# A change to a kernel

A Trainium2 kernel in Tile for eight cores. Each change is traced through the code before it is run; then its result is given, and at the end why.

## The inputs

From the reference program:

~~~python
kernel_name = 'mk_macaron_d1_jaxref_r4_e87e2b'
~~~

The reference program's inputs, by name, type and shape, before any split over the cores:

~~~text
L0_attn_x: bfloat16 [16, 512, 256]
L0_attn_Wq: bfloat16 [256, 1024]
L0_attn_bq: bfloat16 [1024]
L0_attn_Wkv: bfloat16 [256, 2048]
L0_attn_bkv: bfloat16 [2048]
L0_attn_Wo: bfloat16 [1024, 256]
L0_attn_bo: bfloat16 [256]
L0_ffn_slot_query: bfloat16 [1, 16, 256]
L0_ffn_d_Wq: bfloat16 [256, 256]
L0_ffn_d_Wk: bfloat16 [256, 256]
L0_ffn_d_Wv: bfloat16 [256, 256]
L0_ffn_d_Wo: bfloat16 [256, 256]
L0_ffn_d_bq: bfloat16 [256]
L0_ffn_d_bk: bfloat16 [256]
L0_ffn_d_bv: bfloat16 [256]
L0_ffn_d_bo: bfloat16 [256]
L0_ffn_c_Wq: bfloat16 [256, 256]
L0_ffn_c_Wk: bfloat16 [256, 256]
L0_ffn_c_Wv: bfloat16 [256, 256]
L0_ffn_c_Wo: bfloat16 [256, 256]
L0_ffn_c_bq: bfloat16 [256]
L0_ffn_c_bk: bfloat16 [256]
L0_ffn_c_bv: bfloat16 [256]
L0_ffn_c_bo: bfloat16 [256]
L0_ffn_e_ln_g: bfloat16 [16, 256]
L0_ffn_e_ln_b: bfloat16 [16, 256]
L0_ffn_e_W1: bfloat16 [16, 256, 1024]
L0_ffn_e_b1: bfloat16 [16, 1024]
L0_ffn_e_Wg: bfloat16 [16, 256, 1024]
L0_ffn_e_bg: bfloat16 [16, 1024]
L0_ffn_e_W2: bfloat16 [16, 1024, 256]
L0_ffn_e_b2: bfloat16 [16, 256]
~~~

## The kernel

This version passes the check below. Parts that the changes do not touch are left out, as marked.

~~~python
import contextlib
import numpy as np
import ml_dtypes
import concourse.bass as bass
from concourse import mybir
from concourse.replica_groups import get_cc_xor_peer_info
F32 = mybir.dt.float32
BF16 = mybir.dt.bfloat16
F16 = mybir.dt.float16
ACT = mybir.ActivationFunctionType
ALU = mybir.AluOpType
AX = mybir.AxisListType
GROUPS = [list(range(8))]
EXP_SET = "natural_log_exp_and_others"
ALL8 = ("core_a", "core_b", "hbm")
def input_shard_spec():
    spec = {"L0_attn_x": (ALL8, None, None)}
    for n, nd in (("ln_g", 2), ("ln_b", 2), ("W1", 3), ("b1", 2), ("Wg", 3), ("bg", 2), ("W2", 3), ("b2", 2)):
        spec["L0_ffn_e_" + n] = (ALL8,) + (None,) * (nd - 1)
    return spec
C_ID, C_NEG, C_BDM, C_SEL, C_FIRST = np.cumsum([0, 128, 128, 8, 16]).tolist()
C_BS, C_OBD, C_EX, C_CAUS, C_COS, C_SIN, C_END = np.cumsum([C_FIRST, 512, 128, 1024, 128, 512, 512]).tolist()
# ... lines 23 to 41 left out
class Bank:
    def __init__(self, tc):
        self.tc, self.first = tc, None
    def mm(self, out, lhsT, rhs, stop=False):
        nc = self.tc.nc
        i = nc.tensor.matmul(out, lhsT=lhsT, rhs=rhs, start=self.first is None, stop=stop, skip_group_check=True)
        if self.first is None:
            self.first = i
        else:
            self.tc.add_manual_dep(
                i.ins, self.first.ins.name,
                mybir.DependencyInfo(mybir.DependencyClass.NoSync, mybir.DependencyReason.DATA),
                reason="bank clear first",
            )
        return i
def kernel(tc, ins, outs):
    nc = tc.nc
    out = outs[0]
    I = {k[3:]: v.ap() if hasattr(v, "ap") and callable(v.ap) else v for k, v in ins.items()}
    consts_d = nc.inline_tensor(_consts(), name="consts")
    with tc.sbuf_pool(name="w", bufs=1) as W, tc.sbuf_pool(name="a", bufs=1) as A, \
            tc.sbuf_pool(name="tl", bufs=2) as TL, tc.sbuf_pool(name="t", bufs=1) as T, \
            tc.psum_pool(name="ps", bufs=2) as PS:
        def big():
            return PS.tile([128, 2, 512], F32, name="s", bufs=2)
        def otile():
            return PS.tile([128, 2, 512], F32, name="o", bufs=1)
        def gt(shape, dt=F32):
            return PS.tile(shape, dt, name="g", bufs=2)
        def bank():
            return Bank(tc)
        first = contextlib.ExitStack()
        HP = first.enter_context(tc.sbuf_pool(name="hp", bufs=1, reuse_waits="tile"))
        nc.scalar.preload_act_table_set(EXP_SET)
        x0 = [A.tile([128, 4, 256], BF16, name="x0_%d" % b) for b in range(2)]
        xd = I["attn_x"].rearrange("b (t p) d -> p b t d", p=128)
        cst = W.tile([128, C_END], BF16, name="cst")
        def load2(name, cols, eng, pool=W):
            t = pool.tile([128, 2, cols], BF16, name="w_" + name)
            eng.dma_start(out=t[:], in_=I[name].rearrange("(k p) n -> p k n", p=128))
            return t
        R_DQ, R_DV, R_DBO, R_N1 = 0, 2, 4, 6
        R_G, R_B, R_B2, R_CQ, R_CK, R_CV, R_BQ, R_BK, R_BV, R_N = (6 + np.cumsum([0, 4, 4, 4, 2, 2, 2, 8, 8, 8])).tolist()
        stg1 = A.tile([R_N1, 128], BF16, name="stg1")
        stg = A.tile([R_N - R_N1, 128], BF16, name="stg")
        cols = lambda nm: I[nm].rearrange("(r c) -> r c", c=128)
        ecols = lambda nm: I[nm].rearrange("e (r c) -> (e r) c", c=128)
        SY = nc.sync
# ... lines 90 to 92 left out
        slot = A.tile([16, 256], BF16, name="slot")
# ... lines 94 to 106 left out
        eb = W.tile([32, 128], BF16, name="eb")
# ... lines 108 to 110 left out
        eW1 = W.tile([128, 2, 2, 1024], BF16, name="eW1")
        eWg = W.tile([128, 2, 2, 1024], BF16, name="eWg")
        eW2 = W.tile([128, 2, 8, 256], BF16, name="eW2")
        SY.dma_start(out=eW1[:], in_=I["ffn_e_W1"].rearrange("e (k p) f -> p e k f", p=128))
        SY.dma_start(out=eWg[:], in_=I["ffn_e_Wg"].rearrange("e (k p) f -> p e k f", p=128))
        cbo = A.tile([128, 256], BF16, name="cbo")
# ... lines 117 to 123 left out
        wqk = W.tile([128, 2, 2, 1024], BF16, name="wqk")
        SY.dma_start(out=wqk[:, 0], in_=I["attn_Wq"].rearrange("(k p) n -> p k n", p=128))
        SY.dma_start(out=wqk[:, 1], in_=wkv[:, :, 0:1024])
        aWv = W.tile([128, 2, 1024], BF16, name="aWv")
        SY.dma_start(out=aWv[:], in_=wkv[:, :, 1024:2048])
        aWo = W.tile([128, 8, 256], BF16, name="aWo")
        SY.dma_start(out=aWo[:], in_=I["attn_Wo"].rearrange("(k p) n -> p k n", p=128))
        abo = A.tile([128, 256], BF16, name="abo")
# ... lines 132 to 142 left out
        ident16 = W.tile([128, 128], F16, name="ident16")
        ident32 = W.tile([128, 128], F32, name="ident32")
        sel32 = W.tile([128, 16], F32, name="sel32")
# ... lines 146 to 148 left out
        epst = W.tile([128, 1], F32, name="epst")
        nc.vector.memset(epst[:], 1e-5)
        onet = W.tile([128, 1], F32, name="onet")
        nc.vector.memset(onet[:], 1.0)
        mean32 = W.tile([128, 128], F32, name="mean32")
        nc.vector.memset(mean32[:], 1.0 / 256.0)
        def split(pool, name, src, hp, eng=None, **kw):
            hi = pool.tile(list(src.shape), F16, name=name + "h", **kw)
            (eng or nc.vector.tensor_copy)(out=hi[:], in_=src)
            if not hp:
                return [hi]
            lo = pool.tile(list(src.shape), F16, name=name + "l", **kw)
            nc.vector.tensor_tensor(out=lo[:], in0=src, in1=hi[:], op=ALU.subtract)
            return [hi, lo]
        def terms(a, b):
            return [(x, y) for i, x in enumerate(a) for j, y in enumerate(b) if i + j < 2]
        def rstd_of(var_ap, n, name):
            ln = TL.tile([128, n], F32, name="ln" + name)
            p = var_ap.shape[0]
            nc.scalar.activation(out=ln[0:p], in_=var_ap, func=ACT.Ln, bias=epst[0:p, :])
            rs = TL.tile([128, n], F32, name="rs" + name)
            nc.scalar.activation(out=rs[0:p], in_=ln[0:p], func=ACT.Exp, scale=-0.5)
            return rs
        def layernorm_T(x, xnT, hp, pool=TL, ps=gt):
            dt = F32 if hp else xnT[0].dtype
            xn = pool.tile([128, 4, 256], dt, name="xn%d" % hp, bufs=1)
            tl = {}
            def stats():
                st = TL.tile([128, 4, 6], F32, name="st")
                mv = tl["mv"] = TL.tile([128, 4, 2], F32, name="mv")
                for t in range(4):
                    nc.vector.bn_stats(out=st[:, t, :], in_=x[:, t, :])
                for t in range(4):
                    nc.vector.bn_aggr(out=mv[:, t, :], in_=st[:, t, :])
            def scale():
                mv = tl["mv"]
                rs = rstd_of(mv[:, :, 1], 4, "a")
                nb = TL.tile([128, 4], F32, name="nb")
                nc.vector.scalar_tensor_tensor(out=nb[:], in0=mv[:, :, 0], scalar=-1.0, in1=rs[:], op0=ALU.mult, op1=ALU.mult)
                for t in range(4):
                    if t % 2 == 0:
                        nc.scalar.activation(out=xn[:, t, :], in_=x[:, t, :], func=ACT.Identity,
                                             bias=nb[:, t:t + 1], scale=rs[:, t:t + 1])
                    else:
                        nc.vector.tensor_scalar(out=xn[:, t, :], in0=x[:, t, :], scalar1=rs[:, t:t + 1],
                                                scalar2=nb[:, t:t + 1], op0=ALU.mult, op1=ALU.add)
# ... lines 195 to 210 left out
            def stats_scale():
                stats()
                scale()
            return [(stats, scale) if hp and pool is not TL else stats_scale, turn]
        def exchange(dst, src):
            with tc.collective(replica_groups=GROUPS, shared_outs=[dst], sems=1) as cc:
                (recv,) = cc.sems
                inc = cc.remote_dma_broadcast_einops(dst, src, remote_sem=recv, rearrange="R p S f -> S p R f")
                cc.wait_inc(recv, inc, acquire=[dst])
        B2 = range(2)
        def halves(f):
            return [lambda: f(0), lambda: f(1)]
        def go(*fs):
            for f in fs:
                if isinstance(f, (list, tuple)):
                    go(*f)
                else:
                    f()
        F = {}
        def names(fs, ns):
            flat = []
            def walk(x):
                for f in x:
                    walk(f) if isinstance(f, (list, tuple)) else flat.append(f)
            walk(fs)
            F.update(zip(ns.split(), flat, strict=True))
        def order(text):
            for n in text.split():
                F[n]()
        def first_attention(x, b, xnT, hp, pool, VdL, S, ps=gt):
            np_ = 2 if hp else 1
            dAp = dA[:np_]
            mx = T.tile([128, 2], F16, name="mx", bufs=2)
            PT = [(T, pool)[n].tile([128, 4, 256], F16, name="PT%d" % n, bufs=2) for n in range(np_)]
            U = T.tile([128, 2, 128], F32, name="U", bufs=2)
            tl = {}
            attn = S["attn"] = T.tile([128, 2, 16], F32 if hp else F16, name="attn%d" % hp, bufs=2)
            def peak():
                for i in range(2):
                    sp = ps([128, 512])
                    for k in range(2):
                        nc.tensor.matmul(sp[:], lhsT=dA[0][:, k, i * 128:(i + 1) * 128], rhs=xnT[0][:, k, :],
                                         start=k == 0, stop=k == 1)
                    nc.vector.tensor_reduce(out=mx[:, i:i + 1], in_=sp[:], axis=AX.X, op=ALU.max)
# ... lines 255 to 269 left out
            def weigh(t2):
                sb_ = tl[t2] = ps([128, 512])
                bk = bank()
                for tt in range(2):
                    t = t2 * 2 + tt
                    o_ = sb_[:, tt * 256:(tt + 1) * 256]
                    for k in range(2):
                        for xp_, ap_ in terms(xnT, dAp):
                            bk.mm(o_, xp_[:, k, t * 128:(t + 1) * 128], ap_[:, k, :])
                    for i in range(2):
                        bk.mm(o_[:, i * 128:(i + 1) * 128], mx[:, i:i + 1].broadcast_to([128, 128]), negI, stop=i == 1)
            def weights(t2):
                src = tl[t2][:].rearrange("p (t c) -> p t c", t=2)
                ts_ = slice(2 * t2, 2 * t2 + 2)
                if hp:
                    P32 = pool.tile([128, 2, 256], F32, name="P32", bufs=2)
                    nc.scalar.activation(out=P32[:], in_=src, func=ACT.Exp)
                    nc.scalar.copy(out=PT[0][:, ts_], in_=P32[:])
                    nc.vector.tensor_tensor(out=PT[1][:, ts_], in0=P32[:], in1=PT[0][:, ts_], op=ALU.subtract)
                else:
                    nc.scalar.activation(out=PT[0][:, ts_], in_=src, func=ACT.Exp)
            def mix():
                op = ps([128, 2, 129])
                rr = T.tile([128, 2], F32, name="rr", bufs=2)
# ... lines 294 to 307 left out
            def gather_heads():
                ap_ = ps([128, 2, 16])
                for i in range(2):
                    nc.tensor.matmul(ap_[:, i, :], lhsT=U[:, i, :], rhs=sel32[:], start=True, stop=True)
                for i in range(2):
                    nc.vector.tensor_scalar(out=attn[:, i, :], in0=ap_[:, i, :], scalar1=bias[:, R_DV + i:R_DV + i + 1],
                                            scalar2=None, op0=ALU.add)
            return layernorm_T(x, xnT, hp, pool, ps) + [peak, values] + halves(weigh) + halves(weights) + [mix, gather_heads]
        def send_slots(S, hp, ps=gt):
# ... lines 317 to 324 left out
            o_s = T.tile([128, 8, 4], F32, name="o_s", bufs=2)
# ... lines 326 to 328 left out
            S["o_r"] = A.tile([128, 2, 8, 4], F32, name="o_r", bufs=2)
            exchange(S["o_r"][:, 0], o_s[:])
        def experts(S, hp, ps=gt):
# ... lines 332 to 334 left out
            def slot_stats():
                oo = S["o_r"]
                nc.vector.tensor_tensor(out=oo[:, 1], in0=oo[:, 0], in1=oo[:, 0], op=ALU.mult)
                stp = tl["st"] = gt([128, 2, 16])
                for k in range(2):
                    nc.tensor.matmul(stp[:].rearrange("p n (r e) -> p n r e", e=2), lhsT=mean32[:],
                                     rhs=oo[:].rearrange("p n r (k e) -> p n r k e", k=2)[:, :, :, k, :], start=k == 0, stop=k == 1)
            def slot_norm():
# ... lines 343 to 345 left out
                m2 = T.tile([128, 16], F32, name="m2")
                var = T.tile([128, 16], F32, name="var")
                lnv = T.tile([128, 16], F32, name="lnv")
                rs = T.tile([128, 16], F32, name="rsx")
                cg = T.tile([128, 8, 4], F32, name="cg")
                nc.scalar.activation(out=m2[:], in_=stp[:, 0, :], func=ACT.Square)
                nc.vector.tensor_tensor(out=var[:], in0=stp[:, 1, :], in1=m2[:], op=ALU.subtract)
                nc.scalar.activation(out=lnv[:], in_=var[:], func=ACT.Ln, bias=epst[:])
                nc.scalar.activation(out=rs[:], in_=lnv[:], func=ACT.Exp, scale=-0.5)
                spread = lambda a: a.rearrange("p (r e) -> p r e", e=2).unsqueeze(2).broadcast_to([128, 8, 2, 2])
                cgv = cg[:].rearrange("p r (k e) -> p r k e", k=2)
                nc.vector.tensor_tensor(out=cgv, in0=orv, in1=spread(stp[:, 0, :]), op=ALU.subtract)
                cgf = cg[:].rearrange("p r y -> p (r y)")
                nc.vector.tensor_tensor(out=cgf, in0=cgf, in1=flat(rep_["g"]), op=ALU.mult)
                nc.vector.tensor_tensor(out=cgv, in0=cgv, in1=spread(rs[:]), op=ALU.mult)
                hT = tl["hT"] = T.tile([128, np_, 8, 2, 2], F16, name="hT%d" % hp)
                hp_ = [hT[:, n].rearrange("p r k e -> p (r k e)") for n in range(np_)]
                if hp:
                    h32 = T.tile([128, 8, 4], F32, name="h32")
                    hf = h32[:].rearrange("p r y -> p (r y)")
                    nc.vector.tensor_tensor(out=hf, in0=cgf, in1=flat(rep_["b"]), op=ALU.add)
                    nc.vector.tensor_copy(out=hp_[0], in_=hf)
                    nc.vector.tensor_tensor(out=hp_[1], in0=hf, in1=hp_[0], op=ALU.subtract)
                else:
                    nc.vector.tensor_tensor(out=hp_[0], in0=cgf, in1=flat(rep_["b"]), op=ALU.add)
                obT = tl["obT"] = T.tile([128, 8, 4], F32, name="obT")
                nc.gpsimd.tensor_tensor(out=obT[:].rearrange("p r y -> p (r y)"), in0=o_r.rearrange("p r y -> p (r y)"),
                                        in1=flat(rep_["b2"]), op=ALU.add)
            def up():
                hT = tl["hT"]
                zp = tl["z"] = ps([128, 512 if hp else 256])
                zp = zp[:].rearrange("p (w e f n c) -> p w e f n c", w=2, e=2, f=8, n=np_)
                bk = bank()
                bk.mm(zp.rearrange("p w e f n c -> p (w e f) (n c)"), eb[:], bsel.rearrange("p (m c) -> p m c", c=16)[:, :, 0:8 * np_])
                for w, Wt in enumerate((eW1, eWg)):
                    for e in range(2):
                        for f in range(8):
                            for k in range(2):
                                bk.mm(zp[:, w, e, f], Wt[:, e, k, f * 128:(f + 1) * 128], hT[:, :, :, k, e], stop=k == 1)
            def silu():
                zp = tl["z"]
                if hp:
                    z = T.tile([128, 256], F32, name="z")
# ... lines 389 to 395 left out
                u = tl["u"] = T.tile([128, 2, 128], F32, name="u")
                uf = u[:].rearrange("p w c -> p (w c)")
                nc.scalar.activation(out=uf, in_=zf, func=ACT.Exp, scale=-1.0)
                nc.scalar.activation(out=uf, in_=uf, func=ACT.Ln, bias=onet[:])
                nc.scalar.activation(out=uf, in_=uf, func=ACT.Exp, scale=-1.0)
                tl["zf"] = zf
            def gate():
                u = tl["u"]
                uf = u[:].rearrange("p w c -> p (w c)")
                nc.vector.tensor_tensor(out=uf, in0=tl["zf"], in1=uf, op=ALU.mult)
                ug = tl["ug"] = T.tile([128, np_, 2, 8, 8], F16, name="ug%d" % hp)
                gf = [ug[:, n].rearrange("p e f c -> p (e f c)") for n in range(np_)]
                if hp:
                    ug32 = T.tile([128, 128], F32, name="ug32")
                    nc.vector.tensor_tensor(out=ug32[:], in0=u[:, 0, :], in1=u[:, 1, :], op=ALU.mult)
                    nc.vector.tensor_copy(out=gf[0], in_=ug32[:])
                    nc.vector.tensor_tensor(out=gf[1], in0=ug32[:], in1=gf[0], op=ALU.subtract)
                else:
                    nc.vector.tensor_tensor(out=gf[0], in0=u[:, 0, :], in1=u[:, 1, :], op=ALU.mult)
            def down():
                ug = tl["ug"]
# ... lines 417 to 422 left out
                y_s = T.tile([128, 8, 4], F32, name="y_s", bufs=2)
# ... lines 424 to 427 left out
                S["y_r"] = A.tile([128, 8, 4], F32, name="y_r", bufs=2)
                exchange(S["y_r"][:], y_s[:])
            return [slot_stats, slot_norm, up, silu, gate, down]
        def project_q(xnT, hp, S, ps=None):
            np_ = 2 if hp else 1
            qT = S["qT"] = [A.tile([128, 2, 512], F16, name="qT%d" % n, bufs=2) for n in range(np_)]
            qps = {}
            def mm(i):
                if ps is None and i == 0:
                    qps["t"] = otile()
                qp = qps[i] = ps([128, 512]) if ps else qps["t"][:, i, :]
                for k in range(2):
                    for n in range(np_):
                        nc.tensor.matmul(qp[:], lhsT=cWq[:, k, i * 128:(i + 1) * 128], rhs=xnT[n][:, k, :],
                                         start=k == 0 and n == 0, stop=k == 1 and n == np_ - 1)
            def add(i):
                qp = qps[i][:]
                bq = bias[:, R_CQ + i:R_CQ + i + 1]
                nc.scalar.activation(out=qT[0][:, i, :], in_=qp, func=ACT.Identity, bias=bq)
                if hp:
                    nc.vector.scalar_tensor_tensor(out=qT[1][:, i, :], in0=qp, scalar=bq, in1=qT[0][:, i, :],
                                                   op0=ALU.add, op1=ALU.subtract)
            return halves(mm) + [halves(add)]
        def second_attention(S, b, x, x_out, hp, ps=gt):
            np_ = 2 if hp else 1
            tl = {}
            def keys_values():
                yv = S["y_r"][:].rearrange("p r (k e) -> p k r e", k=2)
                oT = [T.tile([128, 2, 16], F16, name="oT%d" % n) for n in range(np_)]
                ov_ = [t[:].rearrange("p k (r e) -> p k r e", e=2) for t in oT]
                nc.vector.tensor_copy(out=ov_[0], in_=yv)
                if hp:
                    nc.vector.tensor_tensor(out=ov_[1], in0=yv, in1=ov_[0], op=ALU.subtract)
                kvp = gt([128, 2, 2, 16])
                bk = bank()
# ... lines 463 to 467 left out
                k32 = T.tile([128, 2, 16], F32 if hp else F16, name="k32_%d" % hp)
                v16 = T.tile([128, 2, 16], F16, name="v16")
                for w, r0, sc, dst in ((0, R_CK, 0.25, k32), (1, R_CV, 1.0, v16)):
                    for i in range(2):
                        nc.vector.tensor_scalar(out=dst[:, i, :], in0=kvp[:, w, i, :],
                                                scalar1=bias[:, r0 + i:r0 + i + 1], scalar2=sc, op0=ALU.add, op1=ALU.mult)
                kk = split(T, "kk", k32[:], True) if hp else [k32]
                def blocks(eng, nm, src):
                    t = T.tile([128, 2, 128], F16, name=nm)
                    eng.tensor_tensor(out=t[:].rearrange("p i (h s) -> p i h s", h=8),
                                      in0=src[:].unsqueeze(2).broadcast_to([128, 2, 8, 16]),
                                      in1=bdm.unsqueeze(1).unsqueeze(3).broadcast_to([128, 2, 8, 16]), op=ALU.mult)
                    return t
                tl["k"] = [blocks(nc.vector, "BDk%d" % n, kk[n]) for n in range(np_)]
                tl["v"] = blocks(nc.gpsimd, "BDv", v16)
            def row_max(a):
                s1 = ps([128, 512])
                for tt in range(2):
                    for i in range(2):
                        t = 2 * a + tt
                        nc.tensor.matmul(s1[:, tt * 256 + i * 128:tt * 256 + (i + 1) * 128],
                                         lhsT=S["qT"][0][:, i, t * 128:(t + 1) * 128], rhs=tl["k"][0][:, i, :],
                                         start=True, stop=True)
                mx = tl["mx", a] = T.tile([128, 32], F16, name="mxc", bufs=4)
                nc.vector.tensor_reduce(out=mx[:], in_=s1[:].rearrange("p (n s) -> p n s", s=16), axis=AX.X, op=ALU.max)
            def max_T(a):
                mp = gt([32, 128], F16)
                nc.tensor.transpose(mp[:], tl["mx", a][:], ident16[:])
                mT = tl["mT", a] = T.tile([32, 128], F16, name="mT", bufs=4)
                nc.vector.tensor_copy(out=mT[:], in_=mp[:])
            def values_out():
                vop = gt([128, 2, 256])
                for i in range(2):
                    nc.tensor.matmul(vop[:, i, :], lhsT=tl["v"][:, i, :], rhs=cWo[:, i, :], start=True, stop=True)
                VO = tl["VO"] = T.tile([128, 2, 256], F16, name="VO", bufs=2)
                nc.vector.scalar_tensor_tensor(out=VO[:], in0=vop[:], scalar=0.5, in1=cbo[:].unsqueeze(1).broadcast_to([128, 2, 256]),
                                               op0=ALU.mult, op1=ALU.add)
            def probs(a):
                P = tl["P", a] = T.tile([128, 2, 256], F16, name="PTc", bufs=4)
                s2 = ps([128, 2, 256])
                bk = bank()
                for i in range(2):
                    for bd_, q_ in terms(tl["k"], S["qT"]):
                        bk.mm(s2[:, i, :], bd_[:, i, :], q_[:, i, 256 * a:256 * a + 256])
                for i in range(2):
                    for tt in range(2):
                        bk.mm(s2[:, i, tt * 128:(tt + 1) * 128], expd[0:32, tt, i, :], tl["mT", a][:], stop=True)
                nc.scalar.activation(out=P[:], in_=s2[:], func=ACT.Exp)
            def normalise(a):
                P = tl["P", a]
                lp = ps([128, 2, 256])
                nc.tensor.matmul(lp[:], lhsT=onesBD, rhs=P[:], start=True, stop=True)
                lnl = T.tile([128, 2, 256], F32, name="lnl", bufs=2)
                nc.scalar.activation(out=lnl[:], in_=lp[:], func=ACT.Ln)
                rl = T.tile([128, 2, 256], F16, name="rl", bufs=2)
                nc.scalar.activation(out=rl[:], in_=lnl[:], func=ACT.Exp, scale=-1.0)
                nc.vector.tensor_tensor(out=P[:], in0=P[:], in1=rl[:], op=ALU.mult)
            def finish(a):
                xp = ps([128, 512])
                bk = bank()
                for i in range(2):
                    for tt in range(2):
                        bk.mm(xp[:, tt * 256:(tt + 1) * 256], tl["P", a][:, i, tt * 128:(tt + 1) * 128], tl["VO"][:, i, :], stop=i == 1)
                sl = slice(2 * a, 2 * a + 2)
                nc.vector.tensor_tensor(out=x_out[:, sl, :], in0=xp[:].rearrange("p (t d) -> p t d", t=2),
                                        in1=x[:, sl, :], op=ALU.add)
            return [keys_values, halves(row_max), halves(max_T), values_out, halves(probs), halves(normalise), halves(finish)]
        def alt(shape, dt=F32):
            t = big()
            n = int(np.prod(shape[1:]))
            v = t[:].rearrange("p a c -> p (a c)")
            if dt != F32:
                v = v.bitcast(dt)
            v = v[:, 0:n]
            return v if len(shape) == 2 else v.rearrange("p (a c) -> p a c", a=shape[1])
        x1 = [A.tile([128, 4, 256], F32, name="x1_%d" % b) for b in B2]
# ... lines 544 to 547 left out
        slotT = HP.tile([128, 2, 16], BF16, name="slotT")
# ... lines 549 to 553 left out
        dWkT = HP.tile([128, 2, 256], BF16, name="dWkT")
        nc.vector.tensor_copy(out=dWkT[:], in_=wps[:])
        bias = W.tile([128, R_N], F32, name="bias")
# ... lines 557 to 564 left out
        qT16 = HP.tile([128, 2, 16], F32, name="qT16")
        for i in range(2):
            nc.vector.tensor_scalar(out=qT16[:, i, :], in0=qps[:, i, :], scalar1=bias[:, R_DQ + i:R_DQ + i + 1],
                                    scalar2=0.25, op0=ALU.add, op1=ALU.mult)
        BDq = HP.tile([128, 2, 128], F32, name="BDq")
        for i in range(2):
            nc.vector.tensor_tensor(
                out=BDq[:, i, :].rearrange("p (h s) -> p h s", h=8),
                in0=qT16[:, i, :].unsqueeze(1).broadcast_to([128, 8, 16]),
                in1=bdm.unsqueeze(2).broadcast_to([128, 8, 16]), op=ALU.mult)
        BDq2 = split(HP, "BDq", BDq[:], True)
        aps = gt([128, 2, 256])
# ... lines 577 to 582 left out
        Vd = [W.tile([128, 4, 2, 129], F16, name="Vd%d" % b) for b in B2]
        VdL = [HP.tile([128, 4, 2, 128], F16, name="VdL%d" % b) for b in B2]
        for b in B2:
            nc.gpsimd.memset(Vd[b][:, :, :, 128:129].rearrange("p t i o -> p (t i o)"), 1.0)
        dcT = W.tile([128, 8, 2, 2], F32, name="dcT")
        for k in range(2):
            nc.gpsimd.tensor_scalar(
                out=dcT[:, :, k], in0=slotT[:, k, :].rearrange("p (r e) -> p r e", e=2),
                scalar1=bias[:, R_DBO + k:R_DBO + k + 1], scalar2=None, op0=ALU.add)
        bps = gt([128, R_N - R_N1], BF16)
        nc.tensor.transpose(bps[:], stg[:], ident[0:R_N - R_N1, 0:R_N - R_N1])
        nc.vector.tensor_copy(out=bias[:, R_N1:R_N], in_=bps[:])
        biasP = W.tile([128, 2], F32, name="biasP")
# ... lines 596 to 598 left out
        wqkP = W.tile([128, 2, 2, 128], BF16, name="wqkP")
        def permute():
            for h in range(2):
                nc.gpsimd.tensor_copy(
                    out=wqkP[:].rearrange("p w k (a b j) -> p (w k) a b j", a=2, b=2)[:, :, :, h, :],
                    in_=wqk[:, :, :, 0:128].rearrange("p w k (a b j) -> p (w k) a b j", a=2, b=2)[:, :, :, 1 - h, :])
        rep_ = {}
        for nm, r0 in (("g", R_G), ("b", R_B), ("b2", R_B2)):
            rep_[nm] = W.tile([128, 8, 2, 2], F32, name="rep" + nm)
            for k in range(2):
                nc.gpsimd.tensor_copy(out=rep_[nm][:, :, k],
                                      in_=bias[:, r0 + k:r0 + 4:2].unsqueeze(1).broadcast_to([128, 8, 2]))
        nc.gpsimd.tensor_scalar(out=cbo[:], in0=cbo[:], scalar1=1.0 / 32.0, scalar2=None, op0=ALU.mult)
        xnT = [[A.tile([128, 2, 512], F16, name="xnT%d" % n, bufs=2) for n in range(2)] for b in B2]
        d0 = first_attention(x0[0], 0, xnT[0], True, HP, VdL[0], S1[0])
        d1 = first_attention(x0[1], 1, xnT[1], True, HP, VdL[1], S1[1], alt)
        def ot(shape):
            return otile()[:].rearrange("p a c -> p (a c)")[:, 0:shape[1]]
# ... lines 617 to 619 left out
        q1 = project_q(xnT[1], True, S1[1])
        s0 = lambda: send_slots(S1[0], True)
        s1 = lambda: send_slots(S1[1], True, alt)
        THREE = {mybir.EngineType.PE, mybir.EngineType.DVE, mybir.EngineType.Activation, mybir.EngineType.Pool}
        xn1T = [A.tile([128, 2, 512], BF16, name="xn1T%d" % b) for b in B2]
        n0, n1 = (layernorm_T(x1[b], [xn1T[b]], False) for b in B2)
        names(d0, "la0 lb0 t0 p0 v0 w00 w01 x00 x01 m0 h0")
        names(d1, "la1 lb1 t1 p1 v1 w10 w11 x10 x11 m1 h1")
        names([s0, s1, permute], "s0 s1 pm")
        for b, (e, c, q, n) in enumerate(((e0, c0, q0, n0), (e1, c1, q1, n1))):
            names([e, c, q, n], " ".join(x + str(b) for x in "st no up si ga do kv ra rb ma mb vo pa pb na nb fa fb qa qb qc qd ns nt".split()))
        order("la0 lb0 t0")
        with tc.manual_schedule(engines=THREE):
            order("""p0 w00 w01 la1 x00 x01 pm v0 lb1 m0 h0 s0 t1 qa0 qb0 st0 no0 p1 up0 si0 ga0 v1 do0 w10 qc0 qd0 w11
                kv0 ra0 rb0 ma0 mb0 x10 x11 pa0 pb0 na0 vo0 nb0 fa0 fb0 ns0 m1 qa1 qb1 nt0 h1 s1 qc1 qd1""")
        first.close()
        x2 = [A.tile([128, 4, 256], F32, name="x2_%d" % b) for b in B2]
        Rall = [A.tile([128, 8, 2, 4], F32, name="Rall%d" % b) for b in B2]
        xn2T = [[A.tile([128, 2, 512], F16, name="xnT0", bufs=2)] for b in B2]
        x3 = [A.tile([128, 4, 256], BF16, name="x0_%d" % b) for b in B2]
        S2 = [{}, {}]
        OFF = [0, 512, 896, 1152, 1280]
        def qk_project(b, c, w, qk):
            pp = gt([128, 512])
            for k in range(2):
                nc.tensor.matmul(pp[:], lhsT=wqk[:, w, k, bass.ds(128 * c, 128)], rhs=xn1T[b][:, k, :], start=k == 0, stop=k == 1)
            nc.scalar.activation(out=qk[:, w, :], in_=pp[:], func=ACT.Identity, bias=bias[:, bass.ds((R_BQ, R_BK)[w] + c, 1)])
        def swap_halves(qs, qk):
            for h in range(4):
                g = h ^ 1
                nc.sync.dma_start(out=qs[32 * h:32 * h + 32], in_=qk[32 * g:32 * g + 32])
        def rotate(qr, qk, qs, after=None):
            for t, cs in ((qk, cosT), (qs, sinT)):
                i = nc.vector.tensor_tensor(out=t[:], in0=t[:], in1=cs.unsqueeze(1).broadcast_to([128, 2, 512]), op=ALU.mult)
                if after is not None:
                    tc.add_manual_dep(i.ins, after.ins.name,
                                      mybir.DependencyInfo(mybir.DependencyClass.NoSync, mybir.DependencyReason.DATA),
                                      reason="rotation order")
            nc.vector.tensor_tensor(out=qr[:], in0=qk[:], in1=qs[:], op=ALU.add)
        def v_project(Va, b, t, hf, ps=gt):
            vp = ps([128, 512])
            for k in range(2):
                nc.tensor.matmul(vp[:], lhsT=xn1T[b][:, k, t * 128:(t + 1) * 128],
                                 rhs=aWv[:, k, 512 * hf:512 * hf + 512], start=k == 0, stop=k == 1)
            nc.vector.tensor_copy(out=Va[:, t, 8 * hf:8 * hf + 8, 0:64], in_=vp[:].rearrange("p (h d) -> p h d", h=8))
        def to_OT(dst, c, Os):
            tp = gt([128, 512], BF16)
            for i in range(4):
                nc.tensor.transpose(tp[:, i * 128:(i + 1) * 128], Os[:, i].rearrange("p h d -> p (h d)"), ident)
            nc.vector.tensor_scalar(out=dst, in0=tp[:], scalar1=bias[:, bass.ds(R_BV + c, 1)], scalar2=None, op0=ALU.add)
        def add_bias(b):
            nc.gpsimd.tensor_tensor(out=x1[b][:], in0=x1[b][:], in1=abo[:].unsqueeze(1).broadcast_to([128, 4, 256]), op=ALU.add)
        def out_begin(OT, cs):
            xp = big()
            bks = [bank(), bank()]
            out_more(OT, cs, xp, bks)
            return xp, bks
        def out_more(OT, cs, xp, bks):
            for t in range(4):
                for c in cs:
                    bks[t // 2].mm(xp[:, t // 2, (t % 2) * 256:(t % 2) * 256 + 256], OT[:, c, t * 128:(t + 1) * 128], aWo[:, c, :],
                                   stop=c == 7)
        def out_end(b, xp):
            for t2 in range(2):
                sl = slice(2 * t2, 2 * t2 + 2)
                nc.vector.tensor_tensor(out=x2[b][:, sl, :], in0=xp[:, t2, :].rearrange("p (t d) -> p t d", t=2),
                                        in1=x1[b][:, sl, :], op=ALU.add)
        def count_safe(b):
            R_ = Rall[b][:].rearrange("p c h i -> p (c h i)")
            hi_ok = TL.tile([128, 64], F32, name="hi_ok", bufs=1)
            nc.vector.tensor_scalar(out=hi_ok[:], in0=R_, scalar1=1e25, scalar2=None, op0=ALU.is_le)
            ok = TL.tile([128, 64], F32, name="ok", bufs=1)
            nc.vector.scalar_tensor_tensor(out=ok[:], in0=R_, scalar=1e-25, in1=hi_ok[:], op0=ALU.is_ge, op1=ALU.mult)
            okc = TL.tile([128, 2], F32, name="okc", bufs=1)
            nc.vector.tensor_reduce(out=okc[:, 0:1], in_=ok[:], axis=AX.X, op=ALU.min)
            nc.vector.memset(okc[:, 1:2], 1.0)
            okp = gt([128, 1])
            nc.tensor.matmul(okp[0:1, :], lhsT=okc[:, 0:1], rhs=okc[:, 1:2], start=True, stop=True)
            oki = TL.tile([1, 1], mybir.dt.int32, name="oki", bufs=2)
            nc.vector.tensor_copy(out=oki[:], in_=okp[0:1, :])
            return oki
        def with_max(b, oki, OT):
            n_ok = nc.values_load(oki[0:1, 0:1], min_val=0, max_val=128)
            with tc.If(n_ok < 128, preferred_fallthrough_block=False):
                with tc.sbuf_pool(name="tb%d" % b, bufs=1) as TB:
                    Vb = TB.tile([128, 4, 128], BF16, name="Vb")
                    qk = TB.tile([128, 2, 512], BF16, name="qkb")
                    qs = TB.tile([128, 2, 512], BF16, name="qsb")
                    qr = TB.tile([128, 2, 512], BF16, name="qrb")
                    Os = TB.tile([128, 4, 2, 64], BF16, name="Osb")
                    with tc.For_i(0, 8, 1) as c:
                        vp = gt([128, 512])
                        for t in range(4):
                            for k in range(2):
                                nc.tensor.matmul(vp[:, t * 128:(t + 1) * 128], lhsT=xn1T[b][:, k, t * 128:(t + 1) * 128],
                                                 rhs=aWv[:, k, bass.ds(128 * c, 128)], start=k == 0, stop=k == 1)
                        nc.vector.tensor_copy(out=Vb[:].rearrange("p t d -> p (t d)"), in_=vp[:])
                        for w in range(2):
                            qk_project(b, c, w, qk)
                        swap_halves(qs, qk)
                        rotate(qr, qk, qs)
                        for i in range(4):
                            for hh in range(2):
                                hs = slice(64 * hh, 64 * hh + 64)
                                sp = gt([128, 512])
                                nc.tensor.matmul(sp[:], lhsT=qr[hs, 0, i * 128:(i + 1) * 128], rhs=qr[hs, 1, :], start=True, stop=True)
                                sm = TB.tile([128, 512], F32, name="sm")
                                nc.vector.tensor_copy(out=sm[:], in_=sp[:])
                                nc.gpsimd.affine_select(out=sm[:], in_=sm[:], pattern=[[-1, 512]], compare_op=ALU.is_ge,
                                                        fill=-3.0e38, base=128 * i, channel_multiplier=1)
                                nm = TB.tile([128, 1], F32, name="nm")
                                nc.vector.tensor_reduce(out=nm[:], in_=sm[:], axis=AX.X, op=ALU.max)
                                nc.vector.tensor_scalar(out=sm[:], in0=sm[:], scalar1=nm[:], scalar2=None, op0=ALU.subtract)
                                ls = TB.tile([128, 1], F32, name="ls")
                                nc.scalar.activation(out=sm[:], in_=sm[:], func=ACT.Exp, scale=0.125, accum_out=ls[:])
                                lr = TB.tile([128, 1], F32, name="lr")
                                nc.vector.reciprocal(out=lr[:], in_=ls[:])
                                pn = TB.tile([128, 512], BF16, name="pn")
                                nc.vector.tensor_scalar(out=pn[:], in0=sm[:], scalar1=lr[:], scalar2=None, op0=ALU.mult)
                                tp = gt([128, 512], BF16)
                                for j in range(i + 1):
                                    nc.tensor.transpose(tp[:, j * 128:(j + 1) * 128], pn[:, j * 128:(j + 1) * 128], ident)
                                pt = TB.tile([128, 512], BF16, name="pt")
                                nc.vector.tensor_copy(out=pt[:, 0:128 * (i + 1)], in_=tp[:, 0:128 * (i + 1)])
                                op = gt([128, 64])
                                for j in range(i + 1):
                                    nc.tensor.matmul(op[:], lhsT=pt[:, j * 128:(j + 1) * 128], rhs=Vb[:, j, 64 * hh:64 * hh + 64],
                                                     start=j == 0, stop=j == i)
                                nc.vector.tensor_copy(out=Os[:, i, hh, :], in_=op[:])
                        to_OT(OT[:, bass.ds(c, 1), :].rearrange("p o t -> p (o t)"), c, Os)
                    xp, _ = out_begin(OT, range(8))
                    out_end(b, xp)
        od = out.rearrange("(r b) (t p) d -> b r p t d", b=2, p=128)
        pieces = ((0, 2), (2, 4))
        def gather(b, every):
            with tc.collective(replica_groups=GROUPS, shared_outs=[every[:]], sems=len(pieces), stream="gather",
                               alternate_barrier_sems=True) as cc:
                for arm in tc.SwitchCoreId([mybir.EngineType.Pool], n=128):
                    me = arm.logical % 8
                    if me == 0:
                        cc.wait_entry_barrier(synchronizes=[every[:]])
                    for (t0, t1), sem in zip(pieces, cc.sems):
                        dst = every[:, :, t0 * 256:t1 * 256]
                        if me == 0:
                            total = sum(bin(get_cc_xor_peer_info(arm.logical + r, r).peer_dma_mask).count("1") for r in range(1, 8))
                            cc.wait_inc(sem, total, acquire=[dst])
                        else:
                            to = get_cc_xor_peer_info(arm.logical, me)
                            cc.remote_dma(dst[:, me, :], x3[b][:, t0:t1, :].rearrange("p t d -> p (t d)"), remote_sem=sem,
                                          pid=to.peer_pid, routing_id=to.peer_routing_id, dma_engine_mask=to.peer_dma_mask)
        def store(b, every):
            ev = every[:].rearrange("p r (t d) -> p r t d", d=256)
            for arm in tc.SwitchCoreId([mybir.EngineType.SP], n=128):
                if arm.logical % 8 == 0:
                    for t0, t1 in pieces:
                        nc.sync.dma_start(out=od[b, 0, :, t0:t1], in_=x3[b][:, t0:t1, :])
                        for t in range(t0, t1):
                            nc.sync.dma_start(out=od[b, 1:8, :, t].rearrange("r p d -> p r d"), in_=ev[:, 1:8, t])
        with tc.sbuf_pool(name="ta", bufs=2, reuse_waits="tile") as TA:
            Va = [TA.tile([128, 4, 16, 65], BF16, name="Va%d" % b, bufs=1) for b in B2]
            OTs = {}
            U_ = [(b, c) for b in range(2) for c in range(8)]
            st = {}
            def proj(u, w):
                if u < 16:
                    if w == 0:
                        st["qk", u] = TA.tile([128, 2, 512], BF16, name="qk", bufs=4)
                    qk_project(*U_[u], w, st["qk", u])
                    if w == 1:
                        st["qs", u] = TA.tile([128, 2, 512], BF16, name="qs", bufs=3)
                        swap_halves(st["qs", u], st["qk", u])
            def proj_first():
                qk = st["qk", 0] = TA.tile([128, 2, 512], BF16, name="qk", bufs=4)
                qs = st["qs", 0] = TA.tile([128, 2, 512], BF16, name="qs", bufs=3)
                qr = st["qr", 0] = TA.tile([128, 2, 512], BF16, name="qr", bufs=3)
                for w in range(2):
                    qk_project(0, 0, w, qk)
                    pp = alt([128, 512])
                    for k in range(2):
                        nc.tensor.matmul(pp, lhsT=wqkP[:, w, k, :], rhs=xn1T[0][:, k, :], start=k == 0, stop=k == 1)
                    nc.vector.scalar_tensor_tensor(out=qs[:, w, :], in0=pp, scalar=biasP[:, w:w + 1], in1=sinT, op0=ALU.add, op1=ALU.mult)
                for w in range(2):
                    nc.vector.tensor_tensor(out=qk[:, w, :], in0=qk[:, w, :], in1=cosT, op=ALU.mult)
                nc.vector.tensor_tensor(out=qr[:], in0=qk[:], in1=qs[:], op=ALU.add)
            def rot(u):
                if u < 16:
                    st["qr", u] = TA.tile([128, 2, 512], BF16, name="qr", bufs=3)
                    rotate(st["qr", u], st.pop(("qk", u)), st.pop(("qs", u)), st.get("last"))
            def scores(u, js):
                if u >= 16:
                    return
                if js[0] == 0:
                    st["P", u] = TA.tile([128, 2, 1280], BF16, name="P")
                P, qr = st["P", u], st["qr", u]
                sp = big()
                o = 0
                for j in js:
                    n = 512 - 128 * j
                    for hh in range(2):
                        st["last"] = nc.tensor.matmul(sp[:, hh, o:o + n], lhsT=qr[64 * hh:64 * hh + 64, 1, j * 128:(j + 1) * 128],
                                         rhs=qr[64 * hh:64 * hh + 64, 0, j * 128:512], start=True, stop=True)
                    o += n
                nc.scalar.activation(out=P[:, :, OFF[js[0]]:OFF[js[-1] + 1]], in_=sp[:, :, 0:o], func=ACT.Exp, scale=0.125)
            def mask(u, j):
                if u < 16:
                    eng = nc.vector if u == 15 else nc.gpsimd
                    step = OFF[j + 1] - OFF[j]
                    if OFF[j] + 2 * step <= 1280:
                        v = st["P", u][:, :, OFF[j]:OFF[j] + 2 * step].rearrange("p h (a c) -> p h a c", a=2)[:, :, :, 0:128]
                        eng.tensor_tensor(out=v, in0=v, in1=causal.unsqueeze(1).unsqueeze(1).broadcast_to([128, 2, 2, 128]),
                                                op=ALU.mult)
                    else:
                        for jj in (j, j + 1):
                            v = st["P", u][:, :, OFF[jj]:OFF[jj] + 128]
                            eng.tensor_tensor(out=v, in0=v, in1=causal.unsqueeze(1).broadcast_to([128, 2, 128]), op=ALU.mult)
            def pv(u, i0, i1):
                if not 0 <= u < 16:
# ... lines 837 to 842 left out
                for i in range(i0, i1):
                    for hh in range(2):
                        for j in range(i + 1):
                            st["bk", u][hh].mm(op[:, hh, 65 * i:65 * i + 65], P[:, hh, OFF[j] + (i - j) * 128:OFF[j] + (i - j + 1) * 128],
                                               Va[b][:, j, 2 * c + hh, :], stop=j == i)
                if i1 == 4:
                    ov = op[:, :, 0:260].rearrange("p h (i c) -> p h i c", c=65)
                    nc.vector.reciprocal(out=Rall[b][:, c], in_=ov[:, :, :, 64])
                    Os = st["Os", u] = TA.tile([128, 4, 2, 64], BF16, name="Os")
                    nc.vector.tensor_tensor(out=Os[:].rearrange("p i h d -> p h i d"), in0=ov[:, :, :, 0:64],
                                            in1=Rall[b][:, c].unsqueeze(3).broadcast_to([128, 2, 4, 64]), op=ALU.mult)
            def tr(u):
                if 0 <= u < 16:
                    b, c = U_[u]
                    if c == 0:
                        OTs[b] = TA.tile([128, 8, 512], BF16, name="OT", bufs=1)
                    to_OT(OTs[b][:, c, :], c, st.pop(("Os", u)))
            vs = [(b, t, hf) for b in B2 for hf in range(2) for t in range(4)]
            def vstep(k=1, ps=gt):
                for _ in range(k):
                    if vs:
                        v_project(Va[vs[0][0]], *vs.pop(0), ps)
            for b in B2:
                nc.vector.memset(Va[b][:, :, :, 64:65].rearrange("p t i o -> p (t i o)"), 1.0)
            call = lambda f, *a: lambda: f(*a)
            names([proj_first, call(add_bias, 0), call(add_bias, 1)], "pf0 ab0 ab1")
            for i in range(16):
                names([vstep], "vs%d" % i)
            for u in range(1, 16):
                names([call(proj, u, 0), call(proj, u, 1), call(rot, u)], "P%da P%db R%d" % (u, u, u))
            for u in range(16):
# ... lines 874 to 876 left out
            with tc.manual_schedule(engines=THREE):
                order("""ab0 pf0 P1a P1b P2a st1 no1 S0a P2b vs0 S0b R1 up1 si1 vs1 vs2 ga1 P3a P3b S0c S1a M0a M0b vs3 do1 R2
                V0a S1b M1a S1c V0b P4a P4b M1b S2a S2b kv1 vs4 P5a M2a ra1 V1a R3 S2c P5b P6a rb1 ma1 V1b S3a vs5 R4
                mb1 S3b M2b pa1 vo1 S3c R5 pb1 T0 M3a na1 V2a V2b nb1 P6b vs6 S4a fa1 T2 T1 fb1 S4b P7a S4c P7b M3b
                ns1 vs7 V3a M4a V3b M4b nt1 ab1""")
            d0, d1 = (first_attention(x2[b], b, xn2T[b], False, TL, None, S2[b], ps) for b, ps in enumerate((gt, alt)))
            e0, e1 = (experts(S2[b], False, ps) for b, ps in enumerate((gt, alt)))
            q0, q1 = (project_q(xn2T[b], False, S2[b], ps) for b, ps in enumerate((gt, None)))
            c0, c1 = (second_attention(S2[b], b, x2[b], x3[b], False, ps) for b, ps in enumerate((gt, alt)))
            for b, (d, e, c, q) in enumerate(((d0, e0, c0, q0), (d1, e1, c1, q1))):
                names([d, call(send_slots, S2[b], False)], " ".join(x % b for x in "l%d t%d p%d v%d w%d0 w%d1 x%d0 x%d1 m%d h%d s%d".split()))
                names([e, c, q], " ".join(x + str(b) for x in "st no up si ga do kv ra rb ma mb vo pa pb na nb fa fb qa qb qc qd".split()))
            for b, x in enumerate("yo"):
                names([lambda b=b: st.update({("xp", b): out_begin(OTs[b], range(4))}), lambda b=b: out_end(b, st["xp", b][0]),
                       lambda b=b: st.update({("oki", b): count_safe(b)}), lambda b=b: with_max(b, st["oki", b], OTs[b])],
                      "%sb %se %sc %sw" % (x, x, x, x))
                for c in range(4, 8):
                    names([lambda b=b, c=c: out_more(OTs[b], (c,), *st["xp", b])], "%s%d" % (x, c))
            with tc.manual_schedule(engines=THREE):
                order("""S5a P8a R6 S5b M5a V4a P8b S5c M5b V4b T3 vs8 S6a P9a R7 S6b M6a V5a P9b S6c M6b V5b T4 vs9 S7a P10a
                R8 S7b M7a V6a P10b S7c M7b V6b T5 vs10 S8a P11a R9 S8b M8a V7a P11b S8c M8b V7b T6 vs11 S9a P12a R10
                S9b M9a V8a P12b S9c M9b V8b T7 yc yb y4 y5 y6 y7 ye vs12""")
            order("yw")
            with tc.manual_schedule(engines=THREE):
                order("""S10a R11 S10b T8 P13a S10c V9a P13b M10a M10b l0 vs13 P14a V9b S11a S11b t0 R12 V10a S11c M11a M11b
                V10b P14b vs14 S12a P15a P15b R13 S12b S12c vs15 V11a T9 V11b S13a M12a v0 S13b R14 p0 S13c V12a M12b
                V12b T10 M13a S14a w00 x00 S14b w01 x01 S14c R15 T11 V13a M13b V13b S15a m0 M14a S15b T12 V14a S15c
                M14b V14b T13 h0 M15a M15b ob V15a s0 V15b o4 T14 T15 o5 st0 oc o6 o7 no0 oe""")
            order("ow")
        with tc.sbuf_pool(name="ev", bufs=1, reuse_waits="tile") as EV:
            every = [EV.tile([128, 8, 1024], BF16, name="every%d" % b) for b in B2]
            names([call(gather, 0, every[0]), call(store, 0, every[0])], "G0 Z0")
            with tc.manual_schedule(engines=THREE):
                order("""qb0 qd0 up0 si0 l1 qa0 ga0 t1 do0 p1 qc0 v1 kv0 w10 w11 ra0 x10 x11 qa1 m1 qb1 h1 s1 rb0 ma0 mb0 st1
                no1 pa0 pb0 up1 qc1 vo0 si1 ga1 na0 do1 nb0 kv1 fa0 qd1 ra1 rb1 ma1 vo1 mb1 pa1 pb1 na1 fb0 G0 Z0 nb1
                fa1 fb1""")
            gather(1, every[1])
            store(1, every[1])
~~~

## The check

Each version is built for the chip and then run in the instruction-level simulator with its race detector on. The run must end, and the outputs must be finite and agree with the reference within bounds. A version can fail by a data race, a semaphore race, a deadlock, NaN or inf, wrong values, a read of memory that it has not written, or a refusal by the build. The simulator fills memory that was never written with NaN and refuses most reads of bytes that still belong to an earlier tile. Tile gives a tile its slot at its first write; tiles of one tag take their slots in the order in which the code first writes them, while other ready work may be reordered; a deadlock over slots is found when the kernel is built.

## Change 1, to the kernel above

~~~diff
--- before.py
+++ after.py
@@ -893,22 +893,22 @@
                 for c in range(4, 8):
                     names([lambda b=b, c=c: out_more(OTs[b], (c,), *st["xp", b])], "%s%d" % (x, c))
             with tc.manual_schedule(engines=THREE):
-                order("""S5a P8a R6 S5b M5a V4a P8b S5c M5b V4b T3 vs8 S6a P9a R7 S6b M6a V5a P9b S6c M6b V5b T4 vs9 S7a P10a
-                R8 S7b M7a V6a P10b S7c M7b V6b T5 vs10 S8a P11a R9 S8b M8a V7a P11b S8c M8b V7b T6 vs11 S9a P12a R10
-                S9b M9a V8a P12b S9c M9b V8b T7 yc yb y4 y5 y6 y7 ye vs12""")
+                order("""S5a S5b S5c R6 V4a V4b M5a S6a S6b S6c T3 P8a R7 P8b P9a V5a M5b V5b T4 S7a S7b vs8 R8 M6a V6a P9b
+                M6b V6b P10a P10b M7a S7c T5 S8a M7b P11a R9 S8b T6 R10 V7a V7b M8a S8c P11b yb S9a vs9 vs10 S9b M9a
+                R11 y4 P12a S9c M8b P12b y5 vs11 M9b S10a V8a T7 V8b P13a y6 y7 S10b M10a yc P13b ye V9a V9b S10c
+                S11a T8 T9""")
             order("yw")
             with tc.manual_schedule(engines=THREE):
-                order("""S10a R11 S10b T8 P13a S10c V9a P13b M10a M10b l0 vs13 P14a V9b S11a S11b t0 R12 V10a S11c M11a M11b
-                V10b P14b vs14 S12a P15a P15b R13 S12b S12c vs15 V11a T9 V11b S13a M12a v0 S13b R14 p0 S13c V12a M12b
-                V12b T10 M13a S14a w00 x00 S14b w01 x01 S14c R15 T11 V13a M13b V13b S15a m0 M14a S15b T12 V14a S15c
-                M14b V14b T13 h0 M15a M15b ob V15a s0 V15b o4 T14 T15 o5 st0 oc o6 o7 no0 oe""")
+                order("""S11b R12 V10a M10b P14a vs12 M11a V10b vs13 S11c S12a P14b R13 S12b T10 P15a P15b M12a l0 vs14 vs15
+                M11b V11a S12c V11b M12b S13a t0 S13b R14 V12a M13a V12b v0 S13c M13b p0 S14a S14b T11 w00 R15 w01
+                x00 x01 V13a S14c V13b S15a T12 M14a m0 S15b V14a M14b M15a S15c M15b V14b h0 T13 ob s0 V15a V15b o4
+                T14 T15 qa0 st0 qc0 o5 oc no0 o6 o7 oe""")
             order("ow")
         with tc.sbuf_pool(name="ev", bufs=1, reuse_waits="tile") as EV:
             every = [EV.tile([128, 8, 1024], BF16, name="every%d" % b) for b in B2]
             names([call(gather, 0, every[0]), call(store, 0, every[0])], "G0 Z0")
             with tc.manual_schedule(engines=THREE):
-                order("""qb0 qd0 up0 si0 l1 qa0 ga0 t1 do0 p1 qc0 v1 kv0 w10 w11 ra0 x10 x11 qa1 m1 qb1 h1 s1 rb0 ma0 mb0 st1
-                no1 pa0 pb0 up1 qc1 vo0 si1 ga1 na0 do1 nb0 kv1 fa0 qd1 ra1 rb1 ma1 vo1 mb1 pa1 pb1 na1 fb0 G0 Z0 nb1
-                fa1 fb1""")
+                order("""up0 l1 si0 t1 ga0 qb0 p1 do0 v1 w10 x10 w11 x11 kv0 m1 qa1 qb1 qd0 h1 s1 ra0 st1 qc1 qd1 no1 vo0 rb0
+                up1 si1 ma0 ga1 mb0 pa0 do1 pb0 na0 kv1 nb0 fa0 ra1 rb1 fb0 G0 Z0 ma1 mb1 pa1 pb1 vo1 na1 nb1 fa1 fb1""")
             gather(1, every[1])
             store(1, every[1])
~~~

### Trace

**Step 1. Hunks, in order.**
- List before `order("yw")`: units S5 to S11, P8 to P13, R6 to R11, M5 to M10, V4 to V9, T3 to T9, vs8 to vs11 and yb, yc, y4 to y7, ye are reordered. It touches, among others, SBUF tags `qk` (4), `qs` (3), `qr` (3), `P` (2), `Os` (2), `OT` (1) and PSUM tags `s` (2), `g` (2), `o` (1). It now runs further, up to `S11a T8 T9`.
- List before `order("ow")`: starts at `S11b`, takes vs12 in, adds `qa0` and `qc0`. Same tags, plus, among others, `qT0` (2) and the `st` tile of tag `g`.
- List in the `ev` block: `qa0` and `qc0` gone, the rest reordered; the gather and store units keep their text.

No function body, shape or index changes.

**Step 2. Do units still run before what they feed?**
For the first list, `proj` fills `st["qk", u]` and `rot` pops it. P8a, P8b and R8 come in that order; so do P11a, P11b (after R9) and R11. R6 and R7 rely on P6 and P7 from the earlier list and on `P6a P6b P7a P7b` there. S10a needs `st["qr", 10]`, written by R10, which stands well before. T9 pops `st["Os", 9]`, set by `if i1 == 4` in V9b, which precedes. `count_safe(0)` reads all of `Rall[0]`; V7b precedes yc. No name is read before it is set in Python. This closes.

**Step 3. The `P` tag, two slots.**
`st["P", u] = TA.tile([128, 2, 1280], BF16, name="P")` has its first write in the exponential of S{u}a, so it needs the tile of u−2 released after V{u−2}b.
- First trip: S6a follows V4b. S7a follows V5b.
- Middle: S8a follows V6b; S9a follows V7b.
- S10a stands before `V8a T7 V8b`. Could this lock? The exponential of S10a on ScalarE waits for V8b on TensorE. TensorE has S10a's matmuls first, which write an `s` tile, not `P`, then V8a, T7, V8b. V8a needs mask M8a and V8b needs M8b, both already listed. ScalarE waits a while, TensorE does not wait on it.
- Last: S11a follows V9b; S15a follows V13b.

No cycle comes from `P`.

**Step 4. The `s` tag while yb holds a slot.**
`xp = big()` in `out_begin` is taken at yb and last read at ye. Between them come S9a, S9b, S9c, S10a and S10b, each with its own `sp = big()`. Is one remaining slot enough? Each `sp` is read by one exponential in its own unit and released, so one slot suffices if the scheduler takes any free slot. The exponential of S10a waits for V8b, and S10b's matmuls come after V8b on TensorE, so TensorE can reach V8b first. With slots taken from a free pool this closes; it is slower only.

**Step 5. The `OT` tag, one slot.**
`OTs[b] = TA.tile([128, 8, 512], BF16, name="OT", bufs=1)` is made in `tr` at `c == 0`: T0 makes `OTs[0]`, T8 makes `OTs[1]`. Both have the same tag and there is one slot.

Who uses `OTs[0]`? T0 to T7 write its eight columns. yb and y4 to y7 read it. The unit yw is `with_max(b, st["oki", b], OTs[b])` with b = 0, and inside its If come:
`to_OT(OT[:, bass.ds(c, 1), :].rearrange("p o t -> p (o t)"), c, Os)`
and
`xp, _ = out_begin(OT, range(8))`.
So yw both writes and reads `OTs[0]`. The accesses are traced whether or not the branch is taken at run time.

Where is T8 now? The old first list stopped at T7, and T8 came after `order("yw")`. The new list ends `S11a T8 T9`, and `order("yw")` follows. So the first write of `OTs[1]`, by VectorE in T8 through `nc.vector.tensor_scalar(out=dst, in0=tp[:], ...)`, asks for the slot while `OTs[0]` still has accessors in yw.

The Python reference is not the trouble: the lambda takes `OTs[0]`, and T8 sets `OTs[1]`, so yw still names the first tile. The trouble is the slot. A tile's release depends on all its accessors, so `OTs[0]` is released only after yw.

**Step 6. Could yw be scheduled ahead of the waiting T8?**
T8 and T9 are in a `manual_schedule` list that includes VectorE and TensorE, and yw is issued after that list. If the list's order binds, T8 waits for yw and yw waits for T8.

If the scheduler were free to put the If first, what then? T8's `tp = gt([128, 512], BF16)` and T9's `tp` are `g` tiles, and `g` has bufs=2. Each is read only by its own `tensor_scalar`, T8's and T9's, both writing into `OTs[1]`. Once TensorE has done the transposes, both `g` slots stay held until `OTs[1]` has a slot. The If's first instruction is a matmul into `vp = gt([128, 512])`, a third `g` tile, and tiles of one tag are first written in code order, so `vp` comes after the two. It needs one of their slots. Hence yw waits while T8's and T9's VectorE reads are outstanding, and they wait for yw. The cycle stands in either reading.

Does `reuse_waits="tile"` on the pool open a way out? There is one `OT` slot, and its bytes are needed by yw after T8 in the program. No printed line gives a second slot.

**Step 7. Remaining places.**
- Second list: `w00 R15 w01 x00 x01` holds two `g` tiles, and no `g` user stands between w00 and x01 besides w01. `qa0 st0 qc0 o5 oc no0`: qa0 and st0 hold both slots, qc0 frees one, oc takes it, no0 frees the other. This closes.
- `qa0` reads `xnT` of b = 0, written in t0, which is earlier. `qc0` writes half of `qT0` before ow, and qd0 writes the other half later, before ra0.
- ow comes after T15, with no third `OT` tile, so the same clash does not occur there.
- Third list: qb0 and qd0 precede ra0; fb0 precedes G0 and Z0. The gather of b = 0 reads `x3[0]` after both finish units. Closed.
- Bodies left out, `pv` and `count_safe` partly among them, do not bear on the `OT` slot.

**Step 8. Weighing.**
The first and certain fault is the single `OT` slot: T8 needs it before yw has finished with `OTs[0]`, and T8 and T9 hold both `g` slots that yw needs. It does not depend on data or timing. Nothing overwrites silently, since Tile will not hand out a held slot; slot allocation finds no way on when the kernel is built. The `s` slot held from yb to ye is a lesser doubt, which closes with a free pool. The forecast is a deadlock over slots at build.

Verdict before the run: it deadlocks (chance of passing: 4 in 100).

### Result

The version deadlocked.

~~~text
concourse.bass_interp.DeadlockException: Deadlock detected!
Tile OT_2083 (needed by I-2089, InstTensorScalarPtr from kernel.py::669) is waiting for a slot of tag 'OT' (without tag= or offset=, a tile's tag is its name) of pool 'ta' (bufs=1); all of that tag's slots are held by OT_1435.
Tile g_2132 (needed by I-2111, BassTileConditionalBlock from kernel.py::703) is waiting for a slot of tag 'g' (without tag= or offset=, a tile's tag is its name) of pool 'ps' (bufs=2); all of that tag's slots are held by g_2084, g_2090.
If the tiles on a line above must be live at the same time, raise bufs= for their tag or give some of them another tag.
Core 0, ins I-2095, InstTensorScalarPtr from kernel.py::669 deadlocked waiting for instruction I-2089, InstTensorScalarPtr from kernel.py::669 to start in instruction I-2095
Core 0, ins I-2410, InstMatmult from kernel.py::819 deadlocked waiting for instruction I-2372, InstMatmult from kernel.py::47 to start in instruction I-2410
Core 0, ins I-2411, InstMatmult from kernel.py::819 deadlocked waiting for instruction I-2372, InstMatmult from kernel.py::47 to start in instruction I-2411
Core 0, ins I-2411, InstMatmult from kernel.py::819 deadlocked waiting for instruction I-2410, InstMatmult from kernel.py::819 to start in instruction I-2411
Core 0, ins I-2412, InstActivation from kernel.py::822 deadlocked waiting for instruction I-2410, InstMatmult from kernel.py::819 to complete in instruction I-2412
Core 0, ins I-2412, InstActivation from kernel.py::822 deadlocked waiting for instruction I-2411, InstMatmult from kernel.py::819 to complete in instruction I-2412
Core 0, ins I-2412, InstActivation from kernel.py::822 deadlocked waiting for instruction I-2372, InstMatmult from kernel.py::47 to start in instruction I-2412
Core 0, ins I-2414, InstTensorTensor from kernel.py::653 deadlocked waiting for instruction I-2411, InstMatmult from kernel.py::819 to start in instruction I-2414
[cut]
~~~

## Trying a fix

Steps 5 and 6 found it. `OT_2083`, needed by `I-2089` (T8), wants the `OT` slot that `OT_1435` holds until yw; `g_2084` and `g_2090` are T8's and T9's `tp`, and `g_2132` belongs to yw's If. The repair issues both transposes after `order("yw")`.

~~~diff
--- before.py
+++ after.py
@@ -897,8 +897,8 @@
                 M6b V6b P10a P10b M7a S7c T5 S8a M7b P11a R9 S8b T6 R10 V7a V7b M8a S8c P11b yb S9a vs9 vs10 S9b M9a
                 R11 y4 P12a S9c M8b P12b y5 vs11 M9b S10a V8a T7 V8b P13a y6 y7 S10b M10a yc P13b ye V9a V9b S10c
-                S11a T8 T9""")
+                S11a""")
             order("yw")
             with tc.manual_schedule(engines=THREE):
-                order("""S11b R12 V10a M10b P14a vs12 M11a V10b vs13 S11c S12a P14b R13 S12b T10 P15a P15b M12a l0 vs14 vs15
+                order("""T8 T9 S11b R12 V10a M10b P14a vs12 M11a V10b vs13 S11c S12a P14b R13 S12b T10 P15a P15b M12a l0 vs14 vs15
                 M11b V11a S12c V11b M12b S13a t0 S13b R14 V12a M13a V12b v0 S13c M13b p0 S14a S14b T11 w00 R15 w01
                 x00 x01 V13a S14c V13b S15a T12 M14a m0 S15b V14a M14b M15a S15c M15b V14b h0 T13 ob s0 V15a V15b o4
~~~

With T8 and T9 behind yw, `OTs[0]` is released before `OTs[1]` is first written, and the If finds both `g` slots free. The two `Os` tiles of units 8 and 9 now stay live across yw, which fills that tag, but V10b and V11b come after T8 and T9. What remains is a hidden fault in the reordered lists, such as the `s` slot held from yb to ye or something in the left-out bodies. Chance of passing: 87 in 100.

The patched version passed the check.

The run confirms that moving T8 and T9 past `order("yw")` clears the slot cycle, and that the other reordered units pass with it; the patched version was not run on a chip. The patch cures the fault for the check. It gives up the placing of T8 and T9 before yw; the rest of the change stays. The two edits only work together, and no second fault showed.

## Why change 1 failed

A tile waits until a slot of its tag is free, and a slot is free only after all accessors of its holder, those traced inside an If included. That follows from the message and the slot scheme. Before the change, the same tag with one slot was safe because T8 came after `order("yw")`, so `OTs[0]` was finished before `OTs[1]` was first written.

On a chip. The build stops while the instructions are being ordered, so no program exists and nothing reaches a chip.

The trace in hindsight. One statement is false: step 7 counts `count_safe` among the bodies partly left out, but it is printed whole; the verdict does not rest on that. Steps 5 and 6 decided it, and the message shows both halves. It also bears out the second reading in step 6: the block waits for a `g` slot, and both are held. Step 4 rested on the condition "taken from a free pool"; the patched version keeps S9a to S10b between yb and ye and passes, which bears its conclusion out. The patched version also keeps the orders that step 7 examined, so its pass agrees with that account.

To carry over. When a reordering moves the first write of a tile ahead of remaining uses of an earlier tile of that tag, in a conditional block or elsewhere, count the tag's slots, and check whether what waits for the slot keeps held any slot, of any tag, that those uses need.
